# A change to a kernel

A Trainium2 kernel in raw Bass. Each change is traced through the code before it is run; then its result is given, and at the end why.

## The inputs

The reference program's inputs, by name, type and shape:

~~~text
x: float32 [4, 1024, 256]
ctx_1024: float32 [4, 77, 256]
mask_BxS2_bk0: bool [4, 77]
L0_attn_wq: float32 [1024, 256]
L0_attn_wk: float32 [1024, 256]
L0_attn_wv: float32 [1024, 256]
L0_attn_wo: float32 [256, 1024]
L0_xattn_Wq: float32 [256, 256]
L0_xattn_bq: float32 [256]
L0_xattn_Wkv: float32 [256, 512]
L0_xattn_bkv: float32 [512]
L0_xattn_Wo: float32 [256, 256]
L0_xattn_bo: float32 [256]
L0_ffn_w_red: float32 [256, 16]
L0_ffn_wg: float32 [8, 16]
L0_ffn_W1: float32 [8, 256, 512]
L0_ffn_b1: float32 [8, 512]
L0_ffn_W2: float32 [8, 512, 256]
L0_ffn_b2: float32 [8, 256]
L1_attn_W_qkv: float32 [256, 192]
L1_attn_b_qkv: float32 [192]
L1_attn_W_out: float32 [64, 256]
L1_attn_b_out: float32 [256]
L1_xattn_in_proj_weight: float32 [256, 768]
L1_xattn_in_proj_bias: float32 [768]
L1_xattn_out_proj_weight: float32 [256, 256]
L1_xattn_out_proj_bias: float32 [256]
L1_ffn_w_r: float32 [256, 1]
L1_ffn_b_r: float32 [1]
L1_ffn_W1: float32 [256, 1024]
L1_ffn_b1: float32 [1024]
L1_ffn_W2: float32 [1024, 256]
L1_ffn_b2: float32 [256]
~~~

## The kernel

This version passes the check below. Parts that the changes do not touch are left out, as marked.

~~~python
from contextlib import ExitStack
import concourse.bass as bass
from concourse import mybir
F32 = mybir.dt.float32
F32R = mybir.dt.float32r
BF16 = mybir.dt.bfloat16
I32 = mybir.dt.int32
ALU = mybir.AluOpType
ACT = mybir.ActivationFunctionType
AX = mybir.AxisListType
P = 128
D = 256
# ... lines 13 to 15 left out
        self.sems = sems
# ... lines 17 to 20 left out
    def inc(self, name, n=1):
        self.count[name] = self.count.get(name, 0) + n
    def at(self, name, back=0):
        value = self.count.get(name, 0) - back
        if self.reg is not None and self.per.get(name, 0):
            assert value > 0 or self.mute, name
            return self.reg * self.per[name] + value
        return value
# ... lines 29 to 40 left out
class Writer(Tally):
    def __init__(self, nc, eng, role, sems, weights=0):
        super().__init__(sems)
        self.nc, self.eng, self.role = nc, eng, role
        self.weights = weights
    def on(self, role):
        return self.role == role and not self.mute
    def wait(self, name, value):
        if isinstance(value, int) and value <= 0:
            return
        self.eng.wait_ge(self.sems[name], value)
    def waits(self, *pairs):
        pairs = [(name, value if isinstance(value, int) else self.eng.to_reg(value)) for name, value in pairs]
        if not all(isinstance(value, int) for _, value in pairs):
            self.eng.wait_ge(self.sems["w"], self.weights)
        for name, value in pairs:
            self.wait(name, value)
# ... lines 58 to 65 left out
class Room:
    def __init__(self, nc, ctx, tag):
        self.nc, self.ctx, self.tag = nc, ctx, tag
        self.sems = []
# ... lines 70 to 75 left out
    def ps(self, name, shape, dt=F32):
        return self.ctx.enter_context(self.nc.psum_tensor(f"{self.tag}_{name}", shape, dt))
    def sem(self, name):
        self.sems.append(self.nc.alloc_semaphore(name=f"{self.tag}_{name}"))
        return self.sems[-1]
class Choice(Room):
    def __init__(self, nc, ctx, X, B, w_r, b_r, W1, b1, W2, b2):
        super().__init__(nc, ctx, "h")
        NT = X.shape[1]
# ... lines 85 to 87 left out
        self.w_r, self.b_r, self.W1, self.b1, self.W2, self.b2 = w_r, b_r, W1, b1, W2, b2
# ... lines 89 to 91 left out
        self.place = self.sb("place", [P, TB], I32)
# ... lines 93 to 106 left out
        self.before = self.sb("before", [P, TB + 1])
# ... lines 108 to 112 left out
        self.at = self.sb("at", [P, NT], I32)
# ... lines 114 to 120 left out
    def constants(self, eng):
# ... lines 122 to 124 left out
        eng.iota(self.place[:, :], [[P, self.TB]], base=0, channel_multiplier=1).then_inc(self.s["cst"], 1)
        eng.wait_ge(self.s["cst"], 4)
        eng.affine_select(out=self.trib[:, :], in_=self.trib[:, :], compare_op=ALU.is_ge, fill=0.0, base=-1,
                          pattern=[[1, P]], channel_multiplier=-1).then_inc(self.s["cst"], 1)
        eng.tensor_copy(self.li[:, :], self.place[:, :]).then_inc(self.s["cst"], 1)
# ... lines 130 to 192 left out
    def places(self, w, b):
        TB, k = self.TB, 5 * b
        cols = slice(b * TB, (b + 1) * TB)
        if w.on("vector"):
            w.eng.scalar_tensor_tensor(out=self.u[:, :], in0=self.li[:, :], scalar=self.before[:, TB:TB + 1],
                                       in1=self.before[:, 0:TB], op0=ALU.add, op1=ALU.subtract).then_inc(self.s["pd"], 1)
            w.eng.wait_ge(self.s["pd"], k + 1)
            w.eng.tensor_tensor(self.d0[:, :], self.before[:, 0:TB], self.u[:, :], ALU.subtract).then_inc(self.s["pd"], 1)
# ... lines 201 to 205 left out
            w.eng.tensor_copy(self.at[:, cols], self.dest[:, :]).then_inc(self.s["at"], 1)
# ... lines 207 to 227 left out
def layer0_self_attention(nc, x, wqT, wkT, wvT, woT, y):
    TOK = x.shape[0]
    HD = 64
    SEG = wqT.shape[1] // HD
    ROWS = SEG * HD
    GH = 4
    GT = GH * HD
    NG = TOK // GT
    KC = ROWS // P
# ... lines 237 to 239 left out
    with ExitStack() as ctx:
        m = Room(nc, ctx, "a")
        wq = m.sb("wq", [P, 2, SEG * HD])
        wk = m.sb("wk", [P, 2, SEG * HD])
        wv = m.sb("wv", [P, 2, SEG * HD])
# ... lines 245 to 249 left out
        xT = m.sb("xT", [P, 2, GT])
        qhi, qlo, khi, klo = (m.sb(n, [P, 2, GH, 512], F32R) for n in ("qhi", "qlo", "khi", "klo"))
        vg = m.sb("vg", [P, 2, 2 * 512])
        qA = m.sb("qA", [P, 2, ROWS], F32R)
        qB = m.sb("qB", [P, 2, ROWS], F32R)
        kA = m.sb("kA", [P, 2, ROWS], F32R)
        kB = m.sb("kB", [P, 2, ROWS], F32R)
# ... lines 257 to 271 left out
        zero = m.sb("zero", [P, 1])
        mhalf = m.sb("mhalf", [P, 1])
        eps = m.sb("eps", [P, 1])
        idle = m.sb("idle", [1, 1])
        psS = m.ps("psS", [P, 2, 2, 512])
        psX = m.ps("psX", [P, 2, 512])
        psO = m.ps("psO", [P, 512])
        psM = m.ps("psM", [P, 512])
        names = ("cst", "cstv", "wq", "wk", "wv", "w", "x", "mi", "md", "ch", "a0", "a1", "b0", "b1", "bv", "mx", "mxr", "mt", "mb", "s", "e",
                 "ad", "pv", "nm", "rec", "ot", "var", "pl", "rstd", "y", "yo", "dv")
        sems = {n: m.sem(n) for n in names}
        block = ctx.enter_context(nc.Block())
        def task_list():
            qk = [("Q", c) for c in range(KC)] + [("K", c) for c in range(KC)]
            places = [(0, "1"), (0, "2"), (0, "2b"), (0, "3b"), (0, "3c"), (0, "3d"),
                      (1, "1"), (1, "2"), (1, "2b"), (1, "3"), (1, "3b"), (1, "3c"), (1, "3d"),
# ... lines 288 to 296 stand in the diff
            if w.on("sync"):
                row, slot = w.fixed(g % NG * GT), w.fixed(g % XB)
                w.waits(("var", w.at("var")), ("mi", w.at("mi")))
                w.eng.dma_start(xg[:, bass.ds(slot, 1), :, :],
                                x[bass.ds(row, GT), :].rearrange("(t p) c -> p t c", p=P)).then_inc(sems["x"], 16)
                w.eng.dma_start(xs[:, :, :], x[bass.ds(row, GT), :].rearrange("(t p) c -> p t c", p=P))\
                    .then_inc(sems["x"], 16)
            w.inc("x", 32)
        def taken(w):
            for b in range(2):
                w.wait(f"a{b}", w.at(f"a{b}", 8 * 16))
                w.wait(f"b{b}", w.at(f"b{b}", 4 * 16))
        def misc(w, what, G, buf, more=True, bank=None, back=0):
            kind = what[0]
            ps = psM if bank is None else bank
            if w.on("tensor"):
                w.wait("md", w.at("md", back))
                if kind == "T":
                    w.wait("x", w.at("x"))
                    for cc in range(2):
                        for tt in range(2):
                            last = w.eng.transpose(ps[:, (2 * cc + tt) * P:(2 * cc + tt + 1) * P],
                                                   xs[:, tt, cc * P:(cc + 1) * P], ident[:, :])
                elif kind in "QK":
                    wt = wq if kind == "Q" else wk
                    c = what[1]
                    if what == ("Q", 0) or what == ("K", 0):
                        w.wait("w" + kind.lower(), 16)
                    for cc in range(2):
                        last = w.eng.matmul(ps[:, 0:GT], wt[:, cc, c * P:(c + 1) * P], xT[:, cc, :],
                                            start=cc == 0, stop=cc == 1)
                elif kind == "V":
                    _, tt, c2 = what
                    if tt == 0 and c2 == 0:
                        w.wait("wv", 16)
                    for cc in range(2):
                        last = w.eng.matmul(ps[:, :], xT[:, cc, tt * P:(tt + 1) * P],
                                            wv[:, cc, c2 * 512:(c2 + 1) * 512], start=cc == 0, stop=cc == 1)
                elif kind == "S":
                    w.wait("ad", w.at("ad", 3 if more else 0))
                    for q in range(2):
                        last = w.eng.matmul(ps[q * HD:(q + 1) * HD, :], ones[:, :], total[:, buf, q * 512:(q + 1) * 512],
                                            start=True, stop=True)
                elif kind == "O":
                    w.wait("w", 16)
                    w.wait("ot", w.at("ot"))
                    for c in range(KC):
                        last = w.eng.matmul(ps[:, 0:D], oT[:, buf, c, :], wo[:, c, :], start=c == 0, stop=c == KC - 1)
                last.then_inc(sems["mi"], 1)
            w.inc("mi")
            if kind == "T":
                if w.on("scalar"):
                    w.wait("mi", w.at("mi"))
                    w.eng.activation(xT[:, :, :].rearrange("p a b -> p (a b)"), ps[:, :], ACT.Copy).then_inc(sems["md"], 1)
            elif kind in "QK":
                hi, lo = (qhi, qlo) if kind == "Q" else (khi, klo)
                c = what[1]
                src = ps[:, 0:GT].rearrange("p (h t) -> p h t", t=HD)
                def dst(t):
                    v = t[:, bass.ds(buf, 1), :, c * HD:(c + 1) * HD]
                    return v.rearrange("p b h t -> p (b h) t")
                if w.on("scalar"):
                    if what == ("Q", 0):
                        taken(w)
                    w.wait("mi", w.at("mi"))
                    w.eng.activation(dst(hi), src, ACT.Copy).then_inc(sems["ch"], 1)
                w.inc("ch")
                if w.on("vector"):
                    if what == ("Q", 0):
                        taken(w)
                    w.wait("ch", w.at("ch"))
                    w.eng.tensor_tensor(dst(lo), src, dst(hi).bitcast(F32), ALU.subtract).then_inc(sems["md"], 1)
            elif kind == "V":
                _, tt, c2 = what
                if w.on("scalar"):
                    w.wait("bv", w.at("bv"))
                    w.wait("mi", w.at("mi"))
                    w.eng.activation(vg[:, tt, c2 * 512:(c2 + 1) * 512], ps[:, :], ACT.Copy).then_inc(sems["md"], 1)
            elif kind == "S":
                if w.on("vector"):
                    w.wait("mi", w.at("mi"))
                    w.eng.transpose(turned[:, :], ps[:, :]).then_inc(sems["md"], 1)
            elif kind == "O":
                if w.on("vector"):
                    w.wait("mi", w.at("mi"))
                    w.wait("yo", w.at("yo"))
                    xr = xg[:, bass.ds(G % XB, 1), buf, :].rearrange("p a c -> p (a c)")
                    w.eng.tensor_tensor(res[:, buf, :], ps[:, 0:D], xr, ALU.add).then_inc(sems["md"], 1)
                    w.wait("md", w.at("md", -1))
                if w.on("vector"):
                    w.link(w.eng.bn_stats(bst[:, buf, :], res[:, buf, :]), "dv")
                    w.eng.memset(idle[:, :], 0.0)
                    w.eng.bn_aggr(mv[:, buf, :], bst[:, buf, :]).then_inc(sems["var"], 1)
                else:
                    w.inc("dv")
                w.inc("var")
            w.inc("md")
        def root(w, buf):
            if w.on("gpsimd"):
                w.wait("y", w.at("y"))
                w.wait("var", w.at("var"))
                w.link(w.eng.tensor_tensor(rstd[:, buf, 0:1], mv[:, buf, 1:2], eps[:, :], ALU.add), "pl")
                w.link(w.eng.tensor_tensor(rstd[:, buf, 1:2], rstd[:, buf, 0:1], mhalf[:, :], ALU.pow), "pl")
                w.link(w.eng.tensor_tensor(rstd[:, buf, 2:3], mv[:, buf, 0:1], rstd[:, buf, 1:2], ALU.mult), "pl")
                w.eng.tensor_tensor(rstd[:, buf, 3:4], zero[:, :], rstd[:, buf, 2:3], ALU.subtract).then_inc(sems["rstd"], 1)
# ... lines 402 to 404 left out
        def norm_out(w, G, buf):
            if w.on("scalar"):
                w.wait("rstd", w.at("rstd"))
                w.eng.activation(res[:, buf, :], res[:, buf, :], ACT.Identity, bias=rstd[:, buf, 3:4],
                                 scale=rstd[:, buf, 1:2]).then_inc(sems["y"], 1)
            w.inc("y")
            if w.on("sync"):
                row = w.fixed(G * GT + buf * P)
                w.waits(("y", w.at("y")))
                w.eng.dma_start(y[bass.ds(row, P), :], res[:, buf, :]).then_inc(sems["yo"], 16)
            w.inc("yo", 16)
        def build(w, gbuf, j, b):
            if w.on("sync"):
                gbuf = w.fixed(gbuf)
                w.waits(("md", w.at("md")), ("s", w.at("s")))
                for t, rows, src, n in ((qA, 0, qhi, "a"), (kA, 0, khi, "a"), (qA, HD, qhi, "a"), (kA, HD, klo, "a"),
                                        (kB, HD, khi, "b"), (qB, HD, qlo, "b")):
                    for par in range(2):
                        w.eng.dma_start(t[rows:rows + HD, b, par * 512:(par + 1) * 512].bitcast(F32),
                                        src[par * HD:(par + 1) * HD, bass.ds(gbuf, 1), j, :].bitcast(F32)).then_inc(sems[f"{n}{b}"], 16)
            w.inc(f"a{b}", 8 * 16)
            w.inc(f"b{b}", 4 * 16)
        def build_v(w, j, b):
            if w.on("sync"):
                w.waits(("md", w.at("md")), ("pv", w.at("pv", 1)))
                tt, half = j // 2, j % 2
                for c2 in range(2):
                    w.eng.dma_start(vd[c2 * HD:(c2 + 1) * HD, b, :, :],
# ... lines 433 to 446 stand in the diff
            w.inc("mx")
            if w.on("vector"):
                w.wait("mx", w.at("mx"))
                w.eng.tensor_reduce(nmax[:, half, u:u + 1], psX[:, half, :], AX.X, ALU.max, negate=True)\
                    .then_inc(sems["mxr"], 1)
            w.inc("mxr")
        def max_rows(w, b):
            if w.on("tensor"):
                w.wait("mxr", w.at("mxr"))
                for half in range(2):
                    last = w.eng.transpose(psX[0:KC, 0, half * P:(half + 1) * P], nmax[:, half, :], ident[:, :])
                last.then_inc(sems["mt"], 1)
            w.inc("mt")
            if w.on("vector"):
                w.wait("mt", w.at("mt"))
                w.link(w.eng.tensor_copy(nT[:, :], psX[0:KC, 0, 0:P]), "dv")
                w.link(w.eng.tensor_tensor(psX[0:KC, 0, 2 * P:3 * P], nT[:, :], psX[0:KC, 0, P:2 * P], ALU.min), "dv")
                w.eng.tensor_tensor(qB[0:KC, b, :].rearrange("p (u q) -> p u q", q=P),
                                    psX[0:KC, 0, 2 * P:3 * P].unsqueeze(1).to_broadcast([KC, KC, P]), rowmask[:, :, :], ALU.mult)\
                    .then_inc(sems["mb"], 1)
# ... lines 467 to 485 stand in the diff
                w.wait("s", w.at("s"))
                w.wait("pv", w.at("pv", {0: 3, 1: 2}.get(kc, 1 - kc % 2)))
                w.wait("ad", w.at("ad", 3 if kc in (0, 5, 6, 7) else 2))
                w.eng.activation(pr[:, n, :], psS[:, half, :, :].rearrange("p a b -> p (a b)"), ACT.Exp, scale=SCALE)\
                    .then_inc(sems["e"], 1)
            w.inc("e")
        def add_up(w, kc, buf):
            if kc == 0:
                return
            n = (w.count["e"] - 1) % RING
            if w.on("gpsimd"):
                w.wait("e", w.at("e"))
                if kc == 1:
# ... lines 499 to 501 left out
                first = pr[:, (n - 1) % RING, :] if kc == 1 else total[:, buf, :]
                w.eng.tensor_tensor(total[:, buf, :], first, pr[:, n, :], ALU.add).then_inc(sems["ad"], 1)
            w.inc("ad")
        def values(w, kc, b):
            n = w.count.get("pv", 0) % RING
            if w.on("tensor"):
                if kc == 0:
                    w.wait("bv", w.at("bv"))
                    w.wait("nm", w.at("nm"))
                w.wait("e", w.at("pv", -1))
                for q in range(2):
                    last = w.eng.matmul(psO[q * HD:(q + 1) * HD, :], vd[:, b, kc, :], pr[:, n, q * 512:(q + 1) * 512],
                                        start=kc == 0, stop=kc == KC - 1)
                last.then_inc(sems["pv"], 1)
            w.inc("pv")
        def take_out(w):
            if w.on("scalar"):
                w.wait("pv", w.at("pv"))
                w.wait("ot", w.at("ot"))
                w.eng.activation(oU[:, :], psO[:, :], ACT.Copy).then_inc(sems["nm"], 1)
            w.inc("nm")
        def turn_back(w):
            if w.on("vector"):
                w.wait("md", w.at("md"))
# ... lines 526 to 536 left out
                                    oU[:, :].rearrange("p (c t) -> p c t", t=HD),
                                    rec[:, :].rearrange("p (c t) -> p c t", t=HD), ALU.mult).then_inc(sems["ot"], 1)
            w.inc("ot")
        def group(w, G, first=False, last=False):
            for j in range(GH):
# ... lines 542 to 594 stand in the diff
                    load_x(w, G + 2)
        def walk(w):
            banks = [psS[:, i // 2, i % 2, :] for i in range(4)] + [psX[:, i, :] for i in range(2)] + [psM[:, :]]
            load_x(w, 0)
            misc(w, ("T",), 0, 0)
            load_x(w, 1)
            for i in range(2 * KC):
                misc(w, ("QK"[i // KC], i % KC), 0, 0, bank=banks[i % 7], back=min(i, 6))
            build(w, 0, 0, 0)
            build(w, 0, 1, 1)
            for tt in range(2):
                for c2 in range(2):
                    misc(w, ("V", tt, c2), 0, 0, bank=banks[2 * tt + c2], back=2 * tt + c2)
            build_v(w, 0, 0)
            if w.role == "tensor":
                w.wait("md", w.at("md"))
            for i in range(2 * KC):
                largest(w, i, 0)
            max_rows(w, 0)
            misc(w, ("T",), 1, 1)
            group(w, 0, first=True)
            w.loop(w.eng, NG - 2, lambda i: group(w, i + 1))
            group(w, NG - 1, last=True)
            misc(w, ("S",), NG - 1, 1, more=False)
            turn_back(w)
            divide(w, GH - 1)
            misc(w, ("O",), NG - 1, 1)
# ... lines 622 to 630 left out
            make_identity(eng, ident, sems["cst"])
            eng.memset(mhalf[:, :], -0.5).then_inc(sems["cst"], 1)
            eng.memset(eps[:, :], EPS).then_inc(sems["cst"], 1)
            eng.memset(zero[:, :], 0.0).then_inc(sems["cst"], 1)
            eng.memset(rowmask[:, :, :], 0.0).then_inc(sems["cst"], 1)
            eng.wait_ge(sems["cst"], 6)
            eng.affine_select(out=rowmask[:, :, :], in_=rowmask[:, :, :], compare_op=ALU.not_equal, fill=1.0, base=0,
                              pattern=[[-1, KC], [0, P]], channel_multiplier=1).then_inc(sems["cst"], 1)
            eng.wait_ge(sems["cst"], 7)
            walk(Writer(nc, eng, "gpsimd", sems))
        @block.vector
        def _(eng):
            eng.memset(ones[:, :], 1.0).then_inc(sems["cstv"], 1)
            eng.memset(qB[0:HD, :, :].bitcast(F32), 0.0).then_inc(sems["cstv"], 1)
            eng.memset(kB[0:HD, :, :].bitcast(F32), 0.0).then_inc(sems["cstv"], 1)
            eng.wait_ge(sems["cstv"], 3)
            eng.memset(kB[0:KC, :, :].bitcast(F32), 1.0).then_inc(sems["cstv"], 1)
            eng.wait_ge(sems["cst"], 7)
            walk(Writer(nc, eng, "vector", sems))
        @block.scalar
        def _(eng):
# ... lines 652 to 655 left out
            eng.wait_ge(sems["cstv"], 4)
            walk(Writer(nc, eng, "scalar", sems))
        @block.tensor
        def _(eng):
            eng.wait_ge(sems["cst"], 2)
            eng.wait_ge(sems["cstv"], 4)
            walk(Writer(nc, eng, "tensor", sems))
def cross_attention(nc, tag, X, y, kv, w_q, b_q, w_k, b_k, w_v, b_v, w_o, b_o, mask, hall=None):
    B, TK, _ = kv.shape
    NT = X.shape[1]
    H, HD, R, NQ = 16, 16, 32, 4
    BT = 512
# ... lines 668 to 674 left out
    with ExitStack() as ctx:
        m = Room(nc, ctx, tag)
        wq, wk = (m.sb(n, [P, 2, NQ * P]) for n in ("wq", "wk"))
        wv, wo = (m.sb(n, [P, 2, D]) for n in ("wv", "wo"))
        bq, bk = (m.sb(n, [P, NQ]) for n in ("bq", "bk"))
        bqs, bks = (m.sb(n, [P, NQ]) for n in ("bqs", "bks"))
        bv = m.sb("bv", [P, D])
# ... lines 682 to 688 left out
        mb = m.sb("mb", [TK, B])
# ... lines 690 to 692 left out
        xT = m.sb("xT", [P, 2, BT])
# ... lines 694 to 697 left out
        E = m.sb("E", [TK, 2, NQ, BT])
# ... lines 699 to 716 left out
        sems = {n: m.sem(n) for n in names}
        block = ctx.enter_context(nc.Block())
        came = {}
        def bank(w):
            return w.count.get("mi", 0) % RB
        def turn_context(w, cc):
# ... lines 723 to 728 left out
                last.then_inc(sems["mi"], 1)
            w.inc("mi")
            if w.on("scalar"):
                w.wait("mi", w.at("mi"))
                w.eng.activation(cxT[:, cc, :], psM[:, k, 0:B * TK], ACT.Copy).then_inc(sems[f"m{k}"], 1)
            w.inc(f"m{k}")
            came["cx", cc] = (f"m{k}", w.at(f"m{k}"))
        def turn_mask(w):
# ... lines 737 to 741 left out
                last.then_inc(sems["mi"], 1)
            w.inc("mi")
            if w.on("vector"):
                w.wait("mi", w.at("mi"))
                w.eng.tensor_copy(mb[:, :], psM[0:TK, k, 0:B * P:P]).then_inc(sems[f"m{k}"], 1)
            w.inc(f"m{k}")
            came["mask"] = (f"m{k}", w.at(f"m{k}"))
        def keys(w):
            if w.on("tensor"):
                w.wait("wk", NS)
# ... lines 752 to 778 left out
        def context_values(w, half):
            k = bank(w)
            if w.on("tensor"):
                w.wait("wv", 32)
# ... lines 783 to 788 left out
                last.then_inc(sems["mi"], 1)
            w.inc("mi")
            if w.on("vector"):
                w.wait("wv", 32)
# ... lines 793 to 808 left out
                last.then_inc(sems["mi"], 1)
# ... lines 810 to 816 left out
        def queries(w, n, c):
            k = bank(w)
            if w.on("tensor"):
                w.wait("wq", 16)
# ... lines 821 to 825 left out
                last.then_inc(sems["mi"], 1)
# ... lines 827 to 836 left out
        def largest(w, n, c, tt):
            b = n // BB
            k = bank(w)
            if w.on("tensor"):
                if n == 0 and tt == 0:
                    w.wait("kb", 4 * c + 4)
                w.wait("qr", 4 * n + c + 1)
                w.wait(f"m{k}", w.at(f"m{k}"))
                w.eng.matmul(psM[:, k, 0:K4], qR[:, n % 2, c, tt * P:(tt + 1) * P],
                             kblk[:, c, b, :, :].rearrange("p i k -> p (i k)"), start=True, stop=True).then_inc(sems["mi"], 1)
            w.inc("mi")
            if w.on("vector"):
                w.wait("mi", w.at("mi"))
                w.eng.tensor_reduce(nmx[:, tt, 4 * c:4 * c + 4], psM[:, k, 0:K4].rearrange("p (i k) -> p i k", k=TK), AX.X, ALU.max,
                                    negate=True).then_inc(sems[f"m{k}"], 1)
            w.inc(f"m{k}")
            came["max", tt] = (f"m{k}", w.at(f"m{k}"))
        def turn_max(w, n):
# ... lines 855 to 860 left out
                last.then_inc(sems["mi"], 1)
            w.inc("mi")
            if w.on("scalar"):
                w.wait("mi", w.at("mi"))
                w.wait("qm", w.at("qm"))
                w.eng.activation(nT[:, :], psM[0:H, k, :], ACT.Copy).then_inc(sems[f"m{k}"], 1)
# ... lines 867 to 872 left out
        def scores(w, n, c):
            b = n // BB
            seq = w.count.get("s", 0)
            if w.on("tensor"):
                if c == 0:
                    w.wait("qm", (n + 1) * 16 * NQ)
                w.wait("ex", w.at("ex"))
                for i in range(4):
                    rows = slice(R * i, R * i + R)
                    last = w.eng.matmul(psS[0:TK, i, :], kF[rows, c, b * TK:(b + 1) * TK], qF[rows, n % 3, c, :],
                                        start=True, stop=True)
                last.then_inc(sems["s"], 1)
            w.inc("s")
            if w.on("scalar"):
                w.wait("s", w.at("s"))
                w.wait("pv", seq - 1)
                out, src = (t.rearrange("p a b -> p (a b)") for t in (E[:, seq % 2, :, :], psS[0:TK, :, :]))
                if mask is not None:
                    if seq == 0:
                        w.wait(*came["mask"])
                    w.eng.activation(out, src, ACT.Exp, bias=mb[:, b:b + 1]).then_inc(sems["ex"], 1)
                else:
                    w.eng.activation(out, src, ACT.Exp).then_inc(sems["ex"], 1)
            w.inc("ex")
        def values(w, n, c):
            b = n // BB
            seq = w.count.get("pv", 0)
            if w.on("tensor"):
                if seq < 2:
                    w.wait(*came["v", seq])
                w.wait("ex", seq + 1)
                w.wait("tk", w.at("tk"))
                for i in range(4):
                    last = w.eng.matmul(psO[R * i:R * i + R, :], vP[:, b, 4 * c + i, :], E[:, seq % 2, i, :], start=True, stop=True)
                last.then_inc(sems["pv"], 1)
            w.inc("pv")
            if w.on("vector"):
                w.wait("pv", w.at("pv"))
                w.eng.transpose(tok[:, :], psO[:, :]).then_inc(sems["tk"], 1)
                w.wait("tk", w.at("tk", -1))
                w.link(w.eng.reciprocal(inv[:, :], tok[:, HD::R]), "dv")
                half = c % 2
                w.link(w.eng.tensor_tensor(oC[:, :].rearrange("p (g r) -> p g r", r=R)[:, :, half * HD:(half + 1) * HD],
                                           tok[:, :].rearrange("p (g r) -> p g r", r=R)[:, :, 0:HD],
                                           inv[:, :].unsqueeze(2).to_broadcast([P, BT // R, HD]), ALU.mult), "dv")
                if half:
                    w.eng.transpose(oT[:, n % 2, c // 2, :], oC[:, :]).then_inc(sems["ot"], 1)
            else:
                w.inc("dv", 2)
            w.inc("tk")
            if c % 2:
                w.inc("ot")
# ... lines 925 to 945 left out
                last.then_inc(sems["mi"], 1)
# ... lines 947 to 981 left out
        def rank(w, b):
# ... lines 983 to 985 left out
                hall.rank(w, b, psM[:, k, :]).then_inc(sems["mi"], 1)
            w.inc("mi")
            if w.on("vector"):
                w.wait("mi", w.at("mi"))
                w.eng.tensor_copy(hall.before[:, :], psM[:, k, 0:hall.TB + 1]).then_inc(sems[f"m{k}"], 1)
# ... lines 991 to 1114 left out
        def _(eng):
            eng.dma_start(cx[:, :, :], kv.rearrange("b k c -> k b c")).then_inc(sems["cx"], 16)
            eng.dma_start(wk[:, :, :], w_k.rearrange("(a p) o -> p a o", p=P)).then_inc(sems["wk"], 16)
            if y is not None:
                eng.dma_start(X[:, 0:4, :], y.rearrange("(t p) c -> p t c", p=P)[:, 0:4, :]).then_inc(sems["x"], 16)
            eng.dma_start(wv[:, :, :], w_v.rearrange("(a p) o -> p a o", p=P)).then_inc(sems["wv"], 16)
            eng.dma_start(bv[:, :], b_v.partition_broadcast(P)).then_inc(sems["wv"], 16)
# ... lines 1122 to 1130 left out
            make_identity(eng, ident, sems["cst"])
            eng.memset(mhalf[:, :], -0.5).then_inc(sems["cst"], 1)
            eng.memset(eps[:, :], EPS).then_inc(sems["cst"], 1)
            eng.memset(zero[:, :], 0.0).then_inc(sems["cst"], 1)
            eng.memset(kblk[:, :, :, :, :].rearrange("p c b i k -> p (c b i k)").bitcast(F32), 0.0).then_inc(sems["cst"], 1)
            eng.wait_ge(sems["cst"], 6)
            walk(Writer(nc, eng, "gpsimd", sems))
        @block.vector
        def _(eng):
            eng.memset(vP[:, :, :, :], 0.0).then_inc(sems["cstv"], 1)
            eng.wait_ge(sems["cstv"], 1)
            eng.memset(vP[:, :, :, HD:HD + 1], 1.0).then_inc(sems["cstv"], 1)
            eng.wait_ge(sems["cst"], 2)
            eng.tensor_reduce(sel0[:, :], ident[:, 0::R], AX.X, ALU.add).then_inc(sems["cstv"], 1)
            eng.tensor_reduce(sel17[:, :], ident[:, HD + 1::R], AX.X, ALU.add).then_inc(sems["cstv"], 1)
            eng.wait_ge(sems["wk"], NS)
            if mask is not None:
                eng.tensor_scalar(mbias[:, :, :], mraw[:, :].bitcast(mybir.dt.uint8).rearrange("p (b k) -> p b k", k=TK), FAR, None,
                                  ALU.mult).then_inc(sems["cstv"], 1)
            else:
                eng.memset(mbias[:, :, :], 0.0).then_inc(sems["cstv"], 1)
            eng.tensor_scalar(bqs[:, :], bq[:, :], SCALE, None, ALU.mult).then_inc(sems["cstv"], 1)
            eng.wait_ge(sems["cstv"], 6)
            eng.tensor_tensor(bqs[:, :], bqs[:, :], sel17[:, :].to_broadcast([P, NQ]), ALU.add).then_inc(sems["cstv"], 1)
            eng.tensor_tensor(bks[:, :], bk[:, :], sel0[:, :].to_broadcast([P, NQ]), ALU.add).then_inc(sems["cstv"], 1)
            eng.wait_ge(sems["cstv"], 8)
            eng.wait_ge(sems["cst"], 6)
            walk(Writer(nc, eng, "vector", sems))
        @block.scalar
        def _(eng):
            for t, src in ((bk, b_k), (bq, b_q)):
                eng.dma_start(t[:, :], src).then_inc(sems["wk"], 16)
            if mask is not None:
                eng.dma_start(mraw[:, :], mask.partition_broadcast(P)).then_inc(sems["wk"], 16)
            eng.dma_start(wq[:, :, :], w_q.rearrange("(a p) o -> p a o", p=P)).then_inc(sems["wq"], 16)
# ... lines 1166 to 1168 left out
            eng.wait_ge(sems["cstv"], 8)
            walk(Writer(nc, eng, "scalar", sems))
        @block.tensor
        def _(eng):
            eng.wait_ge(sems["cst"], 6)
            eng.wait_ge(sems["cstv"], 8)
            walk(Writer(nc, eng, "tensor", sems))
GELU = ACT.Gelu
def sort_by_expert(nc, X, xT, w_red, wg, score, pos, rows, xs):
    NT = X.shape[1]
    E, G = wg.shape
# ... lines 1180 to 1182 left out
    with ExitStack() as ctx:
# ... lines 1184 to 1195 left out
        mx = m.sb("mx", [P, NT])
# ... lines 1197 to 1209 left out
        at = m.sb("at", [P, NT, E])
# ... lines 1211 to 1222 left out
        sems = {n: m.sem(n) for n in names}
# ... lines 1224 to 1234 left out
        def turn(w, k):
# ... lines 1236 to 1245 left out
            if w.on("scalar") and on_scalar(k):
                w.wait("tr", k + 1)
                w.eng.activation(dst, src, ACT.Copy).then_inc(sems["xa"], 1)
# ... lines 1249 to 1251 left out
        def shrink(w, s):
# ... lines 1253 to 1262 left out
            if w.on("scalar"):
                w.wait("r", s + 1)
                w.eng.activation(xr[:, s, :], psR[:, s, :], ACT.Copy).then_inc(sems["re"], 1)
# ... lines 1266 to 1279 left out
        def _(eng):
            eng.wait_ge(sems["wz"], 1)
            eng.dma_start(wr[:, :, 0:G], w_red.rearrange("(a p) g -> p a g", p=P)).then_inc(sems["w"], 16)
# ... lines 1283 to 1290 left out
            make_identity(eng, ident, sems["cst"])
            eng.memset(half[:, :], 0.5).then_inc(sems["cst"], 1)
            for e in range(E):
                eng.memset(first[:, e:e + 1], float(E - e)).then_inc(sems["cst"], 1)
            eng.wait_ge(sems["cst"], C_HALF + E)
            eng.wait_ge(sems["nv"], 2)
            eng.tensor_tensor(nrm[:, 1:2], nrm[:, 0:1], half[:, :], ALU.pow).then_inc(sems["np"], 1)
            eng.memset(ones[:, :], 1.0).then_inc(sems["cst"], 1)
            eng.memset(tri[:, :], 1.0).then_inc(sems["cst"], 1)
            eng.iota(ints[:, 0:NJ], [[1, NJ]], base=0, channel_multiplier=0).then_inc(sems["cst"], 1)
            eng.iota(ints[:, NJ:NJ + NT], [[P, NT]], base=0, channel_multiplier=0).then_inc(sems["cst"], 1)
            eng.iota(ints[:, NJ + NT:], [[0, 1]], base=0, channel_multiplier=1).then_inc(sems["cst"], 1)
            eng.wait_ge(sems["cst"], C_SCAN - 1)
            eng.affine_select(out=tri[:, :], in_=tri[:, :], compare_op=ALU.is_ge, fill=0.0, base=-1,
                              pattern=[[1, P]], channel_multiplier=-1).then_inc(sems["cst"], 1)
# ... lines 1306 to 1312 left out
        def _(eng):
            eng.preload_act_table(ACT.Exp)
            w = Writer(nc, eng, "scalar", sems)
            for k in range(PAIRS):
                turn(w, k)
                if k == PAIRS // 2:
                    w.wait("nt", 1)
                    eng.activation(wnT[:, :], psW[:, 0:E], ACT.Copy).then_inc(sems["nte"], 1)
# ... lines 1321 to 1326 left out
            eng.wait_ge(sems["cst"], C_IDENT)
# ... lines 1328 to 1343 left out
        def _(eng):
# ... lines 1345 to 1364 left out
            eng.tensor_tensor(lg[:, :, :].rearrange("p (q t) e -> p q t e", q=4), logit,
                              spread(mx).rearrange("p (q t) e -> p q t e", q=4), ALU.subtract).then_inc(sems["lgd"], 1)
# ... lines 1367 to 1407 left out
def chosen_mlp(nc, X, hall, back, out):
    B, TB, S, KEEP = hall.B, hall.TB, hall.S, hall.KEEP
# ... lines 1410 to 1412 left out
    GR = 4
    with ExitStack() as ctx:
        m = Room(nc, ctx, "f")
        ident = m.sb("ident", [P, P])
        xT = m.sb("xT", [P, 2, B * KEEP])
# ... lines 1418 to 1426 left out
        nb = m.sb("nb", [P, 2, GR])
# ... lines 1428 to 1436 left out
        sems = {n: m.sem(n) for n in names}
        block = ctx.enter_context(nc.Block())
        def rank(w, b):
# ... lines 1440 to 1442 left out
            if w.on("vector"):
                w.wait("rk", b - 1)
                w.eng.tensor_copy(hall.before[:, :], psP[:, 0:TB + 1]).then_inc(sems["cp"], 1)
# ... lines 1446 to 1451 left out
        def turn(w, b):
# ... lines 1453 to 1459 left out
            for cc in range(2):
                if w.on("scalar"):
                    w.wait("tr", b + 1)
                    w.eng.activation(xT[:, cc, b * KEEP:(b + 1) * KEEP], psT[:, cc, :], ACT.Copy).then_inc(sems["xt"], 1)
# ... lines 1464 to 1544 left out
                                           op0=ALU.mult, op1=ALU.mult).then_inc(sems["nb"], 1)
# ... lines 1546 to 1585 left out
            make_identity(eng, ident, sems["cst"])
            for t in range(2, TB):
                hall.scatter(w, 1, t)
            eng.memset(mhalf[:, :], -0.5).then_inc(sems["cst"], 1)
            eng.memset(eps[:, :], EPS).then_inc(sems["cst"], 1)
            eng.wait_ge(sems["cst"], 4)
# ... lines 1592 to 1676 left out
def layer1_self_attention(nc, X, xT, w_qkv, b_qkv, w_out, b_out, B):
    NT = X.shape[1]
    TB = NT // B
    S = TB * P
    HD = w_out.shape[0]
    KC = S // P
    SCALE = HD ** -0.5
    NW = 16 * 7
    with ExitStack() as ctx:
        m = Room(nc, ctx, "s")
        wq = m.sb("wq", [P, 2, HD])
# ... lines 1688 to 1694 left out
        qA, qB, kA, kB = (m.sb(n, [P, 2, S], F32R) for n in ("qA", "qB", "kA", "kB"))
# ... lines 1696 to 1717 left out
        psX = m.ps("psX", [P, 2, 512])
        names = ("cst", "cstv", "w", "mi", "m0", "m1", "ch", "vt", "kb", "vd", "m16", "qm", "s", "ex", "pv", "nm", "ot",
                 "xb", "var", "pl", "rstd", "y", "dv")
        sems = {n: m.sem(n) for n in names}
        block = ctx.enter_context(nc.Block())
        came = {}
        def bank(w):
# ... lines 1725 to 1733 left out
                last.then_inc(sems["mi"], 1)
# ... lines 1735 to 1742 left out
                                         bias=bq[r, :]).then_inc(sems["ch"], 1)
# ... lines 1744 to 1762 left out
                last.then_inc(sems["mi"], 1)
# ... lines 1764 to 1767 left out
                w.eng.activation(kA[0:HD, d, cols], psX[0:HD, k, :], ACT.Identity, bias=bkv[0:HD, :]).then_inc(sems["ch"], 1)
# ... lines 1769 to 1788 left out
                last.then_inc(sems["mi"], 1)
# ... lines 1790 to 1795 left out
        def largest(w, b, u):
            k, d = bank(w), b % 2
            if w.on("tensor"):
                if u == 0:
                    w.wait(*came["q", b])
                    w.wait(*came["k", b, 0])
                    w.wait(*came["k", b, 1])
                w.wait(f"m{k}", w.at(f"m{k}"))
                w.eng.matmul(psX[:, k, :], qA[:, d, (u // 2) * P:(u // 2 + 1) * P], kA[:, d, (u % 2) * 512:(u % 2 + 1) * 512],
                             start=True, stop=True).then_inc(sems["mi"], 1)
            w.inc("mi")
            if w.on("vector"):
                w.wait("mi", w.at("mi"))
                w.eng.tensor_reduce(mxs[:, u // 2, u % 2:u % 2 + 1], psX[:, k, :], AX.X, ALU.max).then_inc(sems[f"m{k}"], 1)
            w.inc(f"m{k}")
# ... lines 1811 to 1827 left out
                w.eng.transpose(psX[0:16, k, 0:P], m16[:, :].bitcast(F32), ident[:, :]).then_inc(sems["mi"], 1)
# ... lines 1829 to 1836 left out
        def scores(w, b, kc):
            d, n = b % 2, kc % 2
            if w.on("tensor"):
                if kc == 0:
                    w.wait(*came["qm", b])
                    w.wait("kb", 2 * (b + 1))
                w.wait("ex", w.at("ex", 1))
                for a, q in ((0, 0), (0, 1), (1, 0), (1, 1)):
                    kt, qt = (kB, qB) if a else (kA, qA)
                    last = w.eng.matmul(psS[:, n, q, :], kt[:, d, kc * P:(kc + 1) * P], qt[:, d, q * 512:(q + 1) * 512],
                                        start=a == 0, stop=a == 1)
                last.then_inc(sems["s"], 1)
            w.inc("s")
            if w.on("scalar"):
                w.wait("s", w.at("s"))
                w.wait("pv", w.at("s", 2))
                w.eng.activation(pr[:, n, :], psS[:, n, :, :].rearrange("p a b -> p (a b)"), ACT.Exp, scale=SCALE)\
                    .then_inc(sems["ex"], 1)
            w.inc("ex")
        def values(w, b, kc):
            d, n = b % 2, kc % 2
            if w.on("tensor"):
                if kc == 0:
                    w.wait("nm", w.at("nm"))
                    w.wait(*came["vd", b])
                w.wait("ex", w.at("pv", -1))
                for q in range(2):
                    last = w.eng.matmul(psO[:, q, :], vd[:, d, kc, :], pr[:, n, q * 512:(q + 1) * 512],
                                        start=kc == 0, stop=kc == KC - 1)
                last.then_inc(sems["pv"], 1)
            w.inc("pv")
# ... lines 1868 to 1897 left out
                last.then_inc(sems["mi"], 1)
# ... lines 1899 to 2029 left out
            make_identity(eng, ident, sems["cst"])
            eng.memset(rowmask[:, :, :], 0.0).then_inc(sems["cst"], 1)
            eng.wait_ge(sems["cst"], 3)
            for off in (0, KC):
                eng.affine_select(out=rowmask[:, :, :], in_=rowmask[:, :, :], compare_op=ALU.not_equal, fill=1.0,
                                  base=-off, pattern=[[-1, KC], [0, P]], channel_multiplier=1).then_inc(sems["cst"], 1)
                eng.wait_ge(sems["cst"], 4 if off == 0 else 5)
            eng.memset(mhalf[:, :], -0.5).then_inc(sems["cst"], 1)
            eng.memset(eps[:, :], EPS).then_inc(sems["cst"], 1)
            eng.memset(zero[:, :], 0.0).then_inc(sems["cst"], 1)
            eng.wait_ge(sems["cst"], 8)
# ... lines 2041 to 2044 left out
            eng.memset(qB[HD:P, :, :].bitcast(F32), 0.0).then_inc(sems["cstv"], 1)
            eng.memset(kB[HD:P, :, :].bitcast(F32), 0.0).then_inc(sems["cstv"], 1)
# ... lines 2047 to 2063 left out
def expert_mlps(nc, xs, rows, W1, b1, W2, b2, os):
    E, _, H = W1.shape
    NJ = rows.shape[1]
    HC = H // P
    SLOTS = 4
# ... lines 2069 to 2071 left out
    with ExitStack() as ctx:
# ... lines 2073 to 2080 left out
        xT = m.sb("xT", [P, 2, 2, P])
# ... lines 2082 to 2213 left out
def add_experts(nc, X, xT, score, pos, os, hall):
    NT = X.shape[1]
    GR = 4
    NG = NT // GR
    with ExitStack() as ctx:
# ... lines 2219 to 2225 left out
        nb = m.sb("nb", [P, 2, GR])
# ... lines 2227 to 2277 left out
        def turn(w, j):
            for h in range(2):
                bank = 2 * (j % 2) + h
# ... lines 2281 to 2343 left out
def two_layers(nc, a, out):
    B, TK, _ = a["ctx"].shape
    TOK = a["x"].shape[0]
    NT = TOK // P
    E = a["L0_ffn_W1"].shape[0]
# ... lines 2349 to 2353 left out
    with nc.sbuf_tensor("X", [P, NT, D], F32) as X, nc.sbuf_tensor("score", [P, NT], F32) as score, \
            nc.sbuf_tensor("pos", [P, NT], I32) as pos, nc.sbuf_tensor("rows", [P, NJ, 2], I32) as rows:
        cross_attention(nc, "c0", X, y, a["ctx"], *[a["L0_xattn_" + n] for n in ("Wq", "bq", "Wk", "bk", "Wv", "bv", "Wo", "bo")],
                        a["mask"])
        with nc.sbuf_tensor("xT0", [P, 2, TOK], F32) as xT:
            sort_by_expert(nc, X, xT, a["L0_ffn_w_red"], a["L0_ffn_wg"], score, pos, rows, sorted_in)
        expert_mlps(nc, sorted_in, rows, *[a["L0_ffn_" + n] for n in ("W1", "b1", "W2", "b2")], sorted_out)
        with ExitStack() as ctx:
            hall = Choice(nc, ctx, X, B, *[a["L1_ffn_" + n] for n in ("w_r", "b_r", "W1", "b1", "W2", "b2")])
            with nc.sbuf_tensor("xT1", [P, 2, TOK], F32) as xT:
# ... lines 2364 to 2407 left out
~~~

## The check

Each version is built for the chip and then run in the instruction-level simulator with its race detector on. The run must end, and the outputs must be finite and agree with the reference within bounds. A version can fail by a data race, a semaphore race, a deadlock, NaN or inf, wrong values, a read of memory that it has not written, or a refusal by the build. The simulator fills memory that was never written with NaN and refuses most reads of bytes that still belong to an earlier tile. The race detector takes semaphore waits and drains, with what follows from them, as order. Queue order serves between TensorE's matmuls and transposes, except in the row-tile case below; on another engine it does not order a compute instruction's write after an earlier compute instruction's read, whatever the distance. It also counts as data races, when nothing orders them, two engines on one PSUM bank and 32-partition quadrant, reads included; two matmuls from different row tiles of one tiling mode into one bank and quadrant; and two Pool instructions in which different Q7 cores both read or both write the same 16 partitions, the cores being counted from each operand's start partition. A wait on an engine's compute instruction covers its earlier compute instructions. Most reads of SBUF or PSUM bytes last written under another tensor's name are refused, padding included.

## Change 1, to the kernel above

~~~diff
--- before.py
+++ after.py
@@ -288,9 +288,9 @@
                       (2, "1"), (2, "2"), (2, "2b")]
             slots = dict(zip(places, qk, strict=True))
             slots[0, "3"] = slots[2, "3"] = ("O",)
-            for n, place in enumerate(((2, "3b"), (2, "3c"), (2, "3d"), (3, "1"))):
+            for n, place in enumerate(((2, "3b"), (2, "3c"), (3, "3"), (3, "3b"))):
                 slots[place] = ("V", n // 2, n % 2)
-            slots[3, "2"] = ("T",)
+            slots[3, "3d"] = ("T",)
             return slots
         SLOTS = task_list()
         def load_x(w, g):
@@ -433,14 +433,14 @@
                                     vg[half * HD:(half + 1) * HD, tt, c2 * 512:(c2 + 1) * 512]
                                     .rearrange("p (k d) -> p k d", d=HD)).then_inc(sems["bv"], 16)
             w.inc("bv", 2 * 16)
-        def largest(w, i, b):
+        def largest(w, i, b, back=0):
             u, half = i // 2, i % 2
             if w.on("tensor"):
                 if i == 0:
                     w.wait(f"a{b}", w.at(f"a{b}"))
                     w.wait("mb", w.at("mb"))
-                if i == 1:
-                    w.wait("md", w.at("md", 1))
+                if i in (0, 13):
+                    w.wait("md", w.at("md", back))
                 w.wait("mxr", w.at("mxr", 1))
                 w.eng.matmul(psX[:, half, :], qA[:, b, u * P:(u + 1) * P], kA[:, b, half * 512:(half + 1) * 512],
                              start=True, stop=True).then_inc(sems["mx"], 1)
@@ -467,19 +467,23 @@
             else:
                 w.inc("dv", 2)
             w.inc("mb")
-        def scores(w, kc, b):
+        def scores(w, kc, b, a):
             half = kc % 2
             if w.on("tensor"):
-                if kc == 0:
-                    w.wait(f"b{b}", w.at(f"b{b}"))
-                w.wait("e", w.at("e", 1))
-                for a, q in ((0, 0), (0, 1), (1, 0), (1, 1)):
-                    if kc == 0 and a == 1 and q == 0:
-                        w.wait("mb", w.at("mb"))
-                    kt, qt = (kB, qB) if a else (kA, qA)
+                if a == 0:
+                    if kc == 0:
+                        w.wait(f"b{b}", w.at(f"b{b}"))
+                    w.wait("e", w.at("e", 1))
+                elif kc == 0:
+                    w.wait("mb", w.at("mb"))
+                kt, qt = (kB, qB) if a else (kA, qA)
+                for q in range(2):
                     last = w.eng.matmul(psS[:, half, q, :], kt[:, b, kc * P:(kc + 1) * P], qt[:, b, q * 512:(q + 1) * 512],
                                         start=a == 0, stop=a == 1)
-                last.then_inc(sems["s"], 1)
+                if a:
+                    last.then_inc(sems["s"], 1)
+            if a == 0:
+                return
             w.inc("s")
             n = w.count.get("e", 0) % RING
             if w.on("scalar"):
@@ -542,53 +546,62 @@
                 more = not (last and j == GH - 1)
                 b, nb = j % 2, (j + 1) % 2
                 old = not (first and j == 0)
-                def steps(kc):
+                def step(i):
                     if more:
-                        largest(w, 2 * kc, nb)
-                        largest(w, 2 * kc + 1, nb)
+                        largest(w, i, nb, back=int(i == 0 and ((j - 1) % GH, "3d") in SLOTS))
                 def piece(where, bank=None, back=0):
                     task = SLOTS.get((j, where))
                     if task is None:
-                        return
+                        return 0
                     if task[0] == "O":
-                        if old:
-                            misc(w, task, G - (j == 0), 1 if j == 0 else 0)
-                    elif not last:
-                        ahead = 2 if task[0] == "T" else 1
-                        misc(w, task, G + ahead, (G + ahead) % 2, bank=bank, back=back)
+                        if not old:
+                            return 0
+                        misc(w, task, G - (j == 0), 1 if j == 0 else 0)
+                        return 1
+                    if last:
+                        return 0
+                    if bank is not None and w.on("tensor"):
+                        w.wait("mxr", w.at("mxr"))
+                        w.wait("mb", w.at("mb"))
+                    ahead = 2 if task[0] == "T" else 1
+                    misc(w, task, G + ahead, (G + ahead) % 2, bank=bank, back=back)
+                    return 1
                 for p in range(KC // 2):
                     for kc in (2 * p, 2 * p + 1):
-                        scores(w, kc, b)
+                        scores(w, kc, b, 0)
+                        step(2 * kc)
+                        scores(w, kc, b, 1)
                         add_up(w, kc, j % 2)
                         if kc == 2 and j % 2 == 1 and not (first and j == 1):
                             norm_out(w, G - (j == 1), 1 if j == 1 else 0)
                         if kc == KC - 1 and not (last and j >= 2):
                             build(w, (G + (j + 2) // GH) % 2, (j + 2) % GH, b)
-                        steps(kc)
+                        step(2 * kc + 1)
                         if old and kc == 4:
                             turn_back(w)
                         if old and kc == 5:
                             divide(w, (j - 1) % GH)
+                    if p == 1:
+                        piece("1")
                     if p in (1, 2):
-                        piece(f"{p}")
                         values(w, 2 * p - 2, b)
                         values(w, 2 * p - 1, b)
                         if p == 1 and old:
                             misc(w, ("S",), G, (j + 1) % 2)
                         if p == 1 and more:
                             build_v(w, (j + 1) % GH, nb)
-                        piece(f"{p}b")
-                piece("3")
-                values(w, KC - 4, b)
+                    if p == 2:
+                        under = piece("2")
+                        piece("2b", bank=psX[:, 1, :], back=under)
+                for kc in range(KC - 4, KC):
+                    values(w, kc, b)
+                take_out(w)
                 if more:
                     max_rows(w, nb)
-                values(w, KC - 3, b)
-                piece("3b")
-                values(w, KC - 2, b)
-                piece("3c", bank=psX[:, 1, :], back=1)
-                values(w, KC - 1, b)
-                take_out(w)
-                piece("3d", back=1)
+                under = piece("3")
+                others = piece("3b", bank=psX[:, 1, :], back=under)
+                others += piece("3c", bank=psX[:, 0, :], back=under + others)
+                piece("3d", back=others)
                 if j % 2 == 0 and old:
                     root(w, 1 if j == 0 else 0)
                 if j == 1 and not last:
~~~

### Trace

1. Hunks in order.
- task_list: V slots move to (2,"3b"), (2,"3c"), (3,"3"), (3,"3b"); T moves to (3,"3d").
- largest: gets `back`; the tensor wait on `md` moves from i==1 to i in (0, 13).
- scores: split into a=0 and a=1 calls; touches psS, `b`, `e`, `mb`, `s`.
- group: `step(i)` sits between the score halves; `piece` returns 0 or 1 and waits `mxr`/`mb` for psX banks; piece "2" moves behind values 2 and 3; "2b" goes to psX bank 1; the last four values run together, then take_out, then max_rows; "3" uses psM, "3b" psX bank 1, "3c" psX bank 0, "3d" psM, with computed `back` values.

2. Does the slot table still match? The places list has 6 + 7 + 3 = 16 entries, and `zip(..., strict=True)` needs 2*KC = 16, so KC = 8. Slot (3,"3c") is absent and (2,"3d") is absent. Every key used has a matching `piece` call, so no task is dropped.

3. Split scores. For kc=0, a=0 waits `b` and `e`, and writes the two psS banks with start=True. Then `step(0)` writes psX, and a=1 waits `mb` before reading qB. The start flag clears bits only in its own bank, and psX is another bank, so the psS partial sums survive. `s` is incremented only after a=1, and the early `return` keeps the counts the same for every role. The accumulation is sound.

4. Bank psX 1 at "2b". Its last users are largest i=11 and its reduce. Tensor runs `w.wait("mxr", w.at("mxr"))` first, which covers that reduce. Afterwards i=12 uses bank 0, and i=13 uses bank 1 after `w.wait("md", w.at("md", back))` with back=0, which includes the readers of "2b". This bank reuse closes.

5. psX 0 at "3c". max_rows has just used bank 0; tensor waits `mb`, the last vector access there. The next `step(0)` waits `md` with back=1 where a "3d" slot precedes. For j=1 and j=2 the excluded item is a Q/K task, and its predecessors "3b" and "3c" also raise `md` from vector, in queue order. For j=0 the excluded item is T, and "3b" is a V: both raise from scalar. For j=3 back is 0. In the last group the excluded item is T, O or S, all on psM. No psX bank is overwritten early.

6. psM at "3d", back=others. For j=1, "3" makes the count N, "3b" and "3c" make N+2, and the wait is N. All four are vector increments, so N means "3" is finished. For j=3: "3" is V, "3b" is V, others=1, both on scalar; again sound. For first group j=0, O returns 0, "3b" back=0, "3c" back=1, "3d" back=2, each waiting on everything before "3b". Sound.

7. V data. build_v at j=2 reads tt=1 for j=3, and V with tt=1 comes later at (3,"3"), where scalar waits `bv`. build_v at j=3 reads tt=0, produced at (2,"3b") and (2,"3c"), under sync's `md` wait. T overwrites xT at (3,"3d") after scalar's `mi` wait, which follows the V matmuls. Ordered.

8. Remaining mix: (2,"3") is O, whose `md` increment is on vector; (2,"3b") and (2,"3c") are V, with increments on scalar. Take group 0, j=2, where old is true, and let `md` be M before O.
- O: tensor waits md >= M, writes psM, raises `mi`. under=1, count M+1.
- "3b": back=1, so tensor waits md >= M+1-1 = M, already met. It needs `mxr` and `mb`, both raised before O's matmuls. V matmuls go to psX bank 1.
- "3c": back=2, count M+2, again waits M. V goes to psX bank 0.
Neither V waits for O's add.

9. Does anything depend on which increment makes M+1? Vector in O issues `w.eng.tensor_tensor(res[:, buf, :], ...).then_inc(sems["md"], 1)`, then `w.wait("md", w.at("md", -1))`, that is md >= M+1, then `bn_stats(bst..., res...)`. The wait is meant for vector's own increment. Scalar's V does `w.wait("bv", ...)`, `w.wait("mi", ...)`, activation, `then_inc(sems["md"], 1)`. That increment can raise M to M+1 while the add is still in flight.

10. Is there a hidden order between the two? `bv` comes from sync DMAs issued at p==1 of this j, before O. `mi` comes from tensor, whose V matmuls waited only md >= M, `mxr`, `mb` and `wv`; vector raised `mxr` and `mb` before O's add. No path from the add's completion to the V activation exists. Earlier, "3b" used psM with back=0, so tensor waited md >= M+1 before that V, and "3c" came after it; that order is the one removed. The Trainium skill says the per-op DRAIN does not make a same-engine Vector read-after-write safe, so bn_stats really relies on this wait.

11. Could it occur sooner? At group 0, j=0, O is skipped; at j=1 every task raises from vector. At (0,"3") in later groups the followers are Q/K with vector increments queued behind O. So j=2 of group 0 is first, and it repeats in every group but the last, where the V pieces return early.

12. Weighing. Bank reuse, counts and termination hold. The one fault is the vector wait md >= M+1, which either vector's O increment or scalar's V increment can meet, with no order between them. As consequence bn_stats may read `res` unordered, but the ambiguous wait comes first and holds on any schedule for a detector judging order. The forecast is a semaphore race on `md`; a data race on `res` is the next likeliest report.

Verdict before the run: it fails with a semaphore race (chance of passing: 6 in 100).

### Result

The version failed with a semaphore race.

~~~text
SemaphoreRace: Activation (I-2233) increments semaphore 108:a_md from 41 to 42 and is not ordered after DVE (I-1232)'s wait for it >= 41, which can be met by DVE (I-1230) (incremented it to 41) and also by this update: on hardware the wait may pass after either.
~~~

## Trying a fix

Step 9 found this fault: I-1230 is O's residual add, which brings `a_md` to 41, and I-2233 is the first V copy on Activation, bringing it to 42. The repair orders that increment after the add's; a scalar wait keeps the tensor overlap.

~~~diff
--- before.py
+++ after.py
@@ -371,4 +371,5 @@
                 if w.on("scalar"):
                     w.wait("bv", w.at("bv"))
+                    w.wait("md", w.at("md"))
                     w.wait("mi", w.at("mi"))
                     w.eng.activation(vg[:, tt, c2 * 512:(c2 + 1) * 512], ps[:, :], ACT.Copy).then_inc(sems["md"], 1)
~~~

At the first V, `w.at("md")` is 41, so Activation cannot raise 42 before the increment that DVE's wait counted. The second V waits for 42, its own engine's increment. The V matmuls still need only the earlier count. A deadlock would need O's add to depend on a later scalar instruction; its `ot` and `yo` come from earlier scalar work. The main risk is a PSUM or semaphore fault hidden so far, which the printed waits do not show. Chance of passing: 88 in 100.

The patched version passed the check.

The run confirms that ordering scalar's V increment after the add's ends the race and that no deadlock follows; the patched version was not run on a chip. The patch cures the fault. It gives up the overlap of O's add, including its `yo` wait, with the V copy at (2,"3b") and with the scalar work queued behind that copy. "The first V copy" is the first in group 0, since `walk` makes four earlier.

## Why change 1 failed

An increment that a wait did not count, but that can meet it too, is safe only if ordered after the wait or after the increments that it counted. This is the check's semaphore rule. Before the change, V at "3b" used psM with back=0, so tensor, and through `mi` scalar, followed O's increment. A chip can be harmed, since `bn_stats` reads `res` straight after the add. No chip was run.

The trace in hindsight. Steps 8 to 10 decided it. Step 8 is false in "both raised before O's matmuls" as regards `mb`. O's tensor branch waits `md`, `w` and `ot`, none of which waits for this round's `mb`, so the matmuls can precede it. Step 10's version, that vector raised both before O's add, is right and carries the argument. The data race on `res`, named as next likeliest, was not reported in any run, and the patched version passed: its scalar wait leaves only the add's increment to release `bn_stats`.

To carry over. When a change loosens a wait so that jobs finishing on different engines overlap, list every increment of their shared semaphore and check that each exact-count wait, above all an engine's wait on its own result, can be met only by the increments that it counts: every other increment that can meet it must be ordered after the wait or after those increments.
